# Two-layer decoder: retention, cross-attention, gated delta rule, expert layers

A Trainium2 kernel in Tile, and a series of changes to it. Each change is traced through the code, then its result is given.

The kernel keeps `x` in SBUF and passes it through attention, cross-attention and expert stages, with a gated delta-rule stage in pools `g1`, `g1w`, `g1l`, `g1d` and `g1p`. In that stage nine streams of generators are interleaved at build time by `scheduled`, which models engine times and PSUM banks and picks the next step by start time and stream rank. Per step, `conv` and `matrices` make `am` and `at`, `invert` turns 16 by 16 blocks into `tu` through the DRAM tiles `adram` and `tudram`, `delta` makes `mt`, `output` makes `og`, and `project` adds into `x`. The `need` and `set` steps order the emitted code. Semaphores follow tile accesses, and the slots of each tag are taken in the order of first writes in that code.

## The inputs

The reference program's inputs, by name, type and shape:

~~~text
x: float32 [32, 64, 256]
ctx_2048: float32 [32, 64, 256]
L0_attn_wq: float32 [2048, 256]
L0_attn_wk: float32 [512, 256]
L0_attn_wv: float32 [512, 256]
L0_attn_wo: float32 [256, 2048]
L0_xattn_w_in: float32 [192, 64]
L0_xattn_b_in: float32 [192]
L0_xattn_w_out: float32 [64, 64]
L0_xattn_b_out: float32 [64]
L0_xattn_w_ct: float32 [64, 64]
L0_xattn_b_ct: float32 [64]
L0_ffn_gate_w: float32 [256, 8]
L0_ffn_up_w: float32 [256, 1024]
L0_ffn_down_w: float32 [1024, 256]
L0_ffn_expert_weight: float32 [256, 256]
L0_ffn_ln_gamma: float32 [256]
L0_ffn_ln_beta: float32 [256]
L1_attn_w_qkv: float32 [256, 8192]
L1_attn_w_z: float32 [256, 4096]
L1_attn_w_b: float32 [256, 32]
L1_attn_w_a: float32 [256, 32]
L1_attn_conv_w: float32 [8192, 4]
L1_attn_dt_bias: float32 [32]
L1_attn_a_log: float32 [32]
L1_attn_norm_w: float32 [128]
L1_attn_w_out: float32 [4096, 256]
L1_xattn_gamma: float32 []
L1_ffn_gate_w: float32 [64, 256]
L1_ffn_w_gate: float32 [64, 96, 256]
L1_ffn_w_up: float32 [64, 96, 256]
L1_ffn_w_down: float32 [64, 256, 96]
~~~

## The kernel

This version passes the check below. Parts that the changes do not touch are left out, as marked.

~~~python
from contextlib import ExitStack
import numpy as np
import concourse.bass as bass
import concourse.tile as tile
from concourse import mybir
from concourse._compat import with_exitstack
FP = mybir.dt.float32
U8 = mybir.dt.uint8
BF = mybir.dt.bfloat16
I32 = mybir.dt.int32
AF = mybir.ActivationFunctionType
ALU = mybir.AluOpType
AX = mybir.AxisListType
PSUM = bass.MemoryType.PSUM
P = 128
B, S, D = 32, 64, 256
NT = B * S // P
NCH = 4
EPS = 1e-5
def pipelined(work, depth):
    work, active = iter(work), []
    while True:
        if len(active) < depth:
            active += [w for w in (next(work, None),) if w is not None]
        if not active:
            return
        for w in list(active):
            if next(w, w) is w:
                active.remove(w)
def scheduled(streams, banks, known):
    free, times, mode = {}, dict.fromkeys(known, 0.0), [""]
    rings = [([], n) for n in banks]
    class Item:
        def __init__(self, gen, rank):
            self.gen, self.rank, self.ready, self.held = gen, rank, 0.0, []
            self.advance()
        def advance(self):
            self.step = next(self.gen, None)
            while self.step and self.step[0] == "set":
                times[self.step[1]] = self.ready + (self.step[2] if len(self.step) > 2 else 0.0)
                self.step = next(self.gen, None)
        def start(self):
            engine, _, flags = (*self.step, "")[:3]
            t = max(self.ready, free.get(engine, 0.0))
            if engine == "pe" and ("t" in flags) != ("t" in mode[0]):
                t += 0.1
            ring, banks = rings["c" in flags]
            for k in range(flags.count("+")):
                if len(ring) + k >= banks:
                    held = ring[len(ring) + k - banks]
                    t = max(t, float("inf") if held is None else held)
            return t
        def run(self, t):
            engine, us, flags = (*self.step, "")[:3]
            free[engine] = t + us
            self.ready = t + us + (0.25 if engine == "pe" else 0.1)
            if engine == "pe":
                mode[0] = flags
            for _ in range(flags.count("+")):
                ring = rings["c" in flags][0]
                self.held.append((ring, len(ring)))
                ring.append(None)
            if "-" in flags:
                ring, k = self.held.pop(0)
                ring[k] = self.ready
            self.advance()
    lanes = [(iter(w), depth, []) for w, depth in streams]
    while True:
        again = True
        while again:
            again = False
            for rank, (work, depth, items) in enumerate(lanes):
                while len(items) < depth:
                    gen = next(work, None)
                    if gen is None:
                        break
                    items.append(Item(gen, rank))
                for it in list(items):
                    while it.step and it.step[0] == "need" and it.step[1] in times:
                        it.ready = max(it.ready, times[it.step[1]])
                        it.advance()
                        again = True
                    if it.step is None:
                        items.remove(it)
                        again = True
        live = [(it.start(), it) for _, _, items in lanes for it in items if it.step[0] != "need"]
        if not live:
            assert not any(items for _, _, items in lanes), "stuck"
            return
        t, first = min(live, key=lambda p: p[0])
        assert t < float("inf"), "no bank comes free"
        same = [(it.rank, k, s, it) for k, (s, it) in enumerate(live) if it.step[0] == first.step[0] and s <= t + 0.3]
        _, _, s, it = min(same, key=lambda p: p[:2])
        it.run(s)
@with_exitstack
def decoder_kernel(ctx: ExitStack, tc: tile.TileContext, d, out):
    nc = tc.nc
    const = ctx.enter_context(tc.tile_pool(name="const", bufs=1))
    xpool = ctx.enter_context(tc.tile_pool(name="xpool", bufs=1))
    small = ctx.enter_context(tc.tile_pool(name="small", bufs=4))
    def load(pool, src, shape, name, **kw):
        t = pool.tile(shape, FP, name=name, tag=kw.pop("tag", name), **kw)
        nc.sync.dma_start(out=t, in_=src)
        return t
    ident = load(const, d["c_ident"], [P, P], "ident")
    mhalf = const.tile([P, 32], FP, name="mhalf")
    nc.gpsimd.memset(mhalf, -0.5)
    ones = const.tile([P, P], FP, name="ones")
    nc.gpsimd.memset(ones, 1.0)
    x = xpool.tile([P, NT, D], FP, name="x")
    xsrc = d["x"].rearrange("(t p) f -> p t f", p=P)
    def load_x(c):
        nc.sync.dma_start(out=x[:, 4 * c : 4 * c + 4, :], in_=xsrc[:, 4 * c : 4 * c + 4, :])
    load_x(0)
    xT = [None] * NCH
    def make_xT(c, ps):
        xT[c] = xpool.tile([P, 2, 512], FP, name=f"xT{c}", tag=f"xT{c}")
        for half in range(2):
            pt = ps.tile([P, 512], FP, name="pt", tag="ps")
            for k in range(4):
                nc.tensor.transpose(
                    pt[:, k * P : (k + 1) * P], x[:, 4 * c + k, half * P : (half + 1) * P], ident
                )
            nc.scalar.copy(xT[c][:, half, :], pt)
    def layernorm(dst, src):
        n = len(src)
        mv = small.tile([P, n, 2], FP, name="mv", tag="mv")
        for i, s in enumerate(src):
            st = small.tile([P, 6], FP, name="st", tag="st")
            nc.vector.bn_stats(out=st, in_=s)
            nc.vector.bn_aggr(out=mv[:, i, :], in_=st)
        var = small.tile([P, n], FP, name="var", tag="var")
        nc.vector.tensor_scalar(var, mv[:, :, 1], EPS, None, ALU.add)
        rstd = small.tile([P, n], FP, name="rstd", tag="rstd")
# ... lines 135 to 139 left out
    def bcast(ap, n):
        return ap.unsqueeze(len(ap.shape)).to_broadcast([*ap.shape, n])
    def over(ap, n):
        return ap.unsqueeze(1).to_broadcast([ap.shape[0], n, *ap.shape[1:]])
    NE, FF, CAP, TOP, QW = 64, 96, 512, 8, D + 2
    NROW, NPAIR = NE * CAP, B * S * TOP
    queues = ctx.enter_context(tc.tile_pool(name="queues", bufs=1, space=bass.MemoryType.DRAM))
    xbuf = queues.tile([NROW + NPAIR, QW], FP, name="xbuf")
    xq = queues.tile([B * S, D], FP, name="xq")
    ybuf = queues.tile([NPAIR + 8 * P, D], FP, name="ybuf")
    scatters = {}
    def scatter(dst, rows, src, group):
        i = nc.gpsimd.indirect_dma_start(
            out=dst, out_offset=bass.IndirectOffsetOnAxis(ap=rows, axis=0), in_=src, in_offset=None
        ).ins
        tc.declare_no_dep(i, group=group, reason="distinct rows")
        tc.add_to_no_dep_group(group, i)
        scatters.setdefault(group, []).append(i)
    def gathered(load, group):
        for i in scatters.pop(group, ()):
            tc.add_manual_dep(
                load.ins, i.name, mybir.DependencyInfo(mybir.DependencyClass.Sync, mybir.DependencyReason.DATA),
                reason="rows of all scatters",
            )
    with tc.tile_pool(name="a0", bufs=1) as wp, tc.tile_pool(name="a0w", bufs=2) as sb, tc.tile_pool(
        name="a0p", bufs=8, space=PSUM
    ) as ps:
# ... lines 167 to 169 left out
        wq = wp.tile([P, 2, 8, 2, P], FP, name="wq")
# ... lines 171 to 178 left out
        zero = wp.tile([P, 8, QW], FP, name="zero")
# ... lines 180 to 197 left out
        def bank(name):
            return ps.tile([P, 512], FP, name=name, tag="ps")
        def values(c):
            yield "need", ("projected", c - 2)
            xT[c] = xpool.tile([P, 2, 512], FP, name=f"xT{c}", tag=f"xT{c}")
# ... lines 203 to 212 left out
            v[c] = sb.tile([P, 4, 512], FP, name="v", tag="v")
# ... lines 214 to 223 left out
        def rotated(c, w, dst):
            tmp, p2 = sb.tile([P, 2, 2, 512], FP, name="tmp", tag="tmp", bufs=3), []
            for half in range(2):
                yield "pe", 1.75, "+"
                p2.append(bank("pq"))
                for k in range(2):
                    nc.tensor.matmul(p2[half], w[:, k, half, :], xT[c][:, k, :], start=k == 0, stop=k == 1)
                yield "dve", 1.3, "-"
                nc.vector.tensor_tensor(tmp[:, half], over(p2[half], 2), cs, ALU.mult)
            yield "pool", 2.1
            nc.gpsimd.tensor_tensor(dst[:, 0, :], tmp[:, 0, 0], tmp[:, 1, 1], ALU.subtract)
            nc.gpsimd.tensor_tensor(dst[:, 1, :], tmp[:, 1, 0], tmp[:, 0, 1], ALU.add)
        def queries(c, kv, i):
            yield "need", ("xT", c)
            yield "need", ("heads", 4 * c + kv - 2)
            dst = qk[c, kv, i] = sb.tile([P, 2, 512], FP, name="qT", tag=f"qT{i}")
            yield from rotated(c, wq[:, :, 2 * kv + i], dst)
            yield "set", ("rope", c, kv, i)
        def keys(c, g):
            yield "need", ("xT", c)
            yield "need", ("heads", 4 * c + 2 * g - 3)
            dst = sb.tile([P, 2, 512], FP, name="kT", tag="kT", bufs=1)
            yield from rotated(c, wk[:, :, g], dst)
            for kv in (2 * g, 2 * g + 1):
                yield "sp", 1.4
                qk[c, kv, 2] = sb.tile([P, 2, 512], FP, name="kk", tag=f"kk{kv % 2}")
                for n in range(2):
                    nc.sync.dma_start(out=qk[c, kv, 2][halves[n]], in_=dst[halves[kv % 2]])
                yield "set", ("rope", c, kv, 2), 3.0
        def ropes(c):
            for g in range(2):
                yield keys(c, g)
                for kv in (2 * g, 2 * g + 1):
                    yield from (queries(c, kv, i) for i in range(2))
        def heads(c, kv):
# ... lines 259 to 261 left out
            sm = sb.tile([P, 4, 2, 2, 64], FP, name="sm", tag="sm")
# ... lines 263 to 283 left out
            if kv == 0:
                yield "need", ("projected", c - 1)
                oT[c] = sb.tile([P, 4, 16, 2, 64], FP, name="oT", tag="oT", bufs=1)
# ... lines 287 to 303 left out
        def output(c):
            yield "need", ("heads", 4 * c + 3)
            for k4 in range(4):
                yield "pe", 7.0, "+"
                py = ps.tile([P, D], FP, name="py", tag="ps")
                for h in range(16):
                    nc.tensor.matmul(
                        py, oT[c][:, k4, h].rearrange("p n s -> p (n s)"), wo[:, h, :],
                        start=h == 0, stop=h == 15,
                    )
                yield "dve", 0.45, "-"
                nc.vector.tensor_tensor(x[:, 4 * c + k4, :], py, x[:, 4 * c + k4, :], ALU.add)
            yield "set", ("projected", c)
            yield "dve", 4.0
            tiles = [x[:, 4 * c + k4, :] for k4 in range(4)]
            layernorm(tiles, tiles)
# ... lines 320 to 329 left out
    def softmax_attention(wp, sb, ps, prologue, epilogue, banded, after=None, extra=None):
        W = 192 if banded else 256
        lo = [64 * i if banded else 0 for i in range(2)]
        q32s, k32s, vas, mexts = [], [], [], []
        for i in range(3):
            q32s.append(wp.tile([P, 4, 256], FP, name=f"q32{i}"))
            k32s.append(wp.tile([P, 4, 256], FP, name=f"k32{i}"))
            vas.append(wp.tile([P, 2, 4, 160], FP, name=f"va{i}"))
# ... lines 338 to 340 left out
        for i in range(4):
            mexts.append(wp.tile([P, 2, P], FP, name=f"mext{i}"))
            nc.vector.memset(mexts[i], 0.0)
        one8 = wp.tile([P, 4, 32], FP, name="one8")
# ... lines 345 to 347 left out
        if banded:
            maskf = load(wp, d["c_band"], [P, 2 * W], "maskf")
            mask = wp.tile([P, 2 * W], BF, name="mask")
            identb = wp.tile([P, P], BF, name="identb")
# ... lines 352 to 354 left out
        def start(t):
            yield "need", ("pv", t - 3, 3)
            yield from prologue(t, q32s[t % 3], k32s[t % 3], vas[t % 3])
            yield "set", ("loaded", t), 3.0
        def unit(t, r):
# ... lines 360 to 364 left out
            if banded:
                sc = []
                for us in (0.55, 1.2):
                    yield "pe", us, "+"
                    sc.append(ps.tile([P, 2, 512], FP, name="sc", tag="sc", bufs=3))
# ... lines 370 to 373 left out
            else:
                yield "pe", 1.0, "++"
                sc = [ps.tile([P, 2, 512], FP, name="sc", tag="sc", bufs=3) for _ in range(2)]
# ... lines 377 to 395 left out
            pm = ps.tile([P, 2, P], FP, name="pm", tag="misc")
# ... lines 397 to 399 left out
            qb = sb.tile([P, 256], FP, name="qb", tag="qb")
# ... lines 401 to 404 left out
            sc = [ps.tile([P, 2, 512], FP, name="sc", tag="sc", bufs=3) for _ in range(2)]
# ... lines 406 to 415 left out
            eT = sb.tile([P, 4, 2, W], FP, name="eT", tag="eT", bufs=3)
# ... lines 417 to 432 left out
            if r == 0:
                sums[t] = ps.tile([P, 2, 256], FP, name="po", tag="po")
# ... lines 435 to 445 left out
        def finish(t):
            yield "need", ("pv", t, 3)
            yield "act", 0.6
            oe = sb.tile([P, 2, 256], FP, name="oe", tag="oe")
# ... lines 450 to 452 left out
            rs = sb.tile([P, 256], FP, name="rs", tag="rs")
            nc.vector.reciprocal(rs, oe[:, 1, :])
            yield "dve", 0.45
            o = sb.tile([P, 256], FP, name="o", tag="o")
# ... lines 457 to 459 left out
        def norm(t):
            xt = x[:, t, :]
            yield "dve", 0.95
            st = small.tile([P, 6], FP, name="st", tag="st")
            nc.vector.bn_stats(out=st, in_=xt)
            mv = small.tile([P, 2], FP, name="mv1", tag="mv1")
            nc.vector.bn_aggr(out=mv, in_=st)
            var = small.tile([P, 1], FP, name="var1", tag="var1")
            nc.vector.tensor_scalar(var, mv[:, 1:2], EPS, None, ALU.add)
            yield "pool", 0.7
            rstd = small.tile([P, 1], FP, name="rstd1", tag="rstd1")
# ... lines 471 to 473 left out
        def ended(t):
            yield from finish(t)
            yield from norm(t)
            yield "set", ("normed", t)
        def later(t):
            yield "need", ("normed", t)
            yield from after(t)
# ... lines 481 to 490 left out
    def quarters(dst, src):
        for ng in range(4):
            nc.sync.dma_start(
                out=dst[32 * ng : 32 * ng + 8, :, :],
                in_=src[32 * ng : 32 * ng + 32, :].rearrange("(r d) f -> d r f", d=8),
            )
    def va_heads(va, lt):
        return va[:, lt].rearrange("p g (r c) -> p g r c", c=40)[:, :, :, :8]
    ctxp = ctx.enter_context(tc.tile_pool(name="ctxp", bufs=2))
    with tc.tile_pool(name="x0", bufs=1) as wp, tc.tile_pool(name="x0w", bufs=2) as sb, tc.tile_pool(
        name="x0d", bufs=2, space=bass.MemoryType.DRAM
    ) as dp, tc.tile_pool(name="x0p", bufs=1, space=PSUM) as ps:
# ... lines 503 to 508 left out
        def prologue(t, q32, k32, va):
            ctxs[t] = load(ctxp, d["ctx"][t * P : (t + 1) * P, :], [P, 256], "ctx_t")
            xt = x[:, t, :]
            for i, dst in enumerate((q32, k32)):
                yield "pe", 0.45, "+c"
                pqk = ps.tile([P, 256], FP, name="pqk", tag="misc")
                nc.tensor.matmul(pqk, win[:, i, :], xt, start=True, stop=True)
                yield "act", 0.45, "-"
                qks = sb.tile([P, 256], FP, name="qks", tag=f"qks{i}")
                nc.scalar.activation(qks, pqk, AF.Identity, bias=bias[:, i : i + 1])
                yield "sp", 3.0
                qd = dp.tile([P, 256], FP, name="qd", tag=f"qd{i}")
# ... lines 521 to 523 left out
            pv = ps.tile([P, 2, P], FP, name="pv", tag="misc")
# ... lines 525 to 534 left out
        def epilogue(t, oT):
            xt = x[:, t, :]
            yield "pe", 0.45, "+c"
            py = ps.tile([P, 256], FP, name="py", tag="misc")
            nc.tensor.matmul(py, wout, oT, start=True, stop=True)
            yield "act", 0.45, "-"
            yr = sb.tile([P, 256], FP, name="yr", tag="yr")
            nc.scalar.activation(yr, py, AF.Relu, bias=bias[:, 2:3])
            yield "pool", 0.7
            y = sb.tile([P, 256], FP, name="y", tag="y")
            nc.gpsimd.tensor_tensor(y, yr, ctxs.pop(t), ALU.mult)
            yield "pe", 0.45, "+c"
            pc = ps.tile([P, 256], FP, name="pc", tag="misc")
# ... lines 548 to 551 left out
    with tc.tile_pool(name="f0", bufs=1) as wp, tc.tile_pool(name="f0w", bufs=2) as sb, tc.tile_pool(
        name="f0p", bufs=8, space=PSUM
    ) as ps:
        up = load(wp, d["up_w"].rearrange("(k p) e -> p k e", p=P), [P, 2, 1024], "up")
        down = load(wp, d["down_w"].rearrange("(k p) e -> p k e", p=P), [P, 8, D], "down")
        eg = wp.tile([P, 2, D + 8], FP, name="eg")
# ... lines 558 to 561 left out
        for c in range(NCH):
            make_xT(c, ps)
            hT = sb.tile([P, 8, 512], FP, name="hT", tag="hT")
            for f in range(8):
                ph = ps.tile([P, 512], FP, name="ph", tag="ps")
# ... lines 567 to 570 left out
                hr = sb.tile([P, 512], FP, name="hr", tag="hr")
# ... lines 572 to 574 left out
            for k4 in range(4):
                cols = slice(k4 * P, (k4 + 1) * P)
                pe = ps.tile([P, D + 8], FP, name="pe", tag="ps")
                for k in range(2):
                    nc.tensor.matmul(pe, xT[c][:, k, cols], eg[:, k, :], start=k == 0, stop=k == 1)
                py = ps.tile([P, D], FP, name="py", tag="ps")
                for f in range(8):
                    nc.tensor.matmul(py, hT[:, f, cols], down[:, f, :], start=f == 0, stop=f == 7)
                m8 = sb.tile([P, 8], FP, name="m8", tag="m8")
                nc.vector.max(out=m8, in_=pe[:, D : D + 8])
                sc = sb.tile([P, 1], FP, name="sc", tag="sc")
                nc.vector.tensor_tensor(sc, m8[:, 0:1], m8[:, 1:2], ALU.add)
                ye = sb.tile([P, D], FP, name="ye", tag="ye")
                nc.scalar.activation(ye, pe[:, :D], AF.Copy, scale=sc)
                y = sb.tile([P, D], FP, name="y", tag=f"y{k4}")
# ... lines 590 to 598 left out
    with tc.tile_pool(name="g1", bufs=1) as wp, tc.tile_pool(
        name="g1d", bufs=1, space=bass.MemoryType.DRAM
    ) as dp, tc.tile_pool(name="g1p", bufs=6, space=PSUM) as ps, ExitStack() as stage:
        def pstile(name):
            return ps.tile([P, 512], FP, name=name, tag="ps")
        id32 = load(wp, d["c_id32"], [P, 32], "id32")
        low = load(wp, d["c_low"], [P, S], "low")
        lvl = wp.tile([P, 16], U8, name="lvl")
        wmask = wp.tile([P, 2, 16, 16], U8, name="wmask")
        PITCH = 65 * S
        adram = [dp.tile([2, 2, 8, PITCH], FP, name=f"adram{i}") for i in range(3)]
        tudram = [dp.tile([2, 2, 2, 8, PITCH], FP, name=f"tudram{i}") for i in range(3)]
        gdram = dp.tile([16, NCH, 2, 4, 2, S], FP, name="gdram")
        gall = wp.tile([P, NT, 32], FP, name="gall")
        wo16 = [wp.tile([P, 2, 16, 16], FP, name=f"wo16{i}") for i in range(2)]
        xis = [[wp.tile([P, 8, 32], FP, name=f"xi{l}{i}") for i in range(2)] for l in range(2)]
# ... lines 615 to 621 left out
        half = wp.tile([P, 4], FP, name="half")
# ... lines 623 to 625 left out
        beta = wp.tile([P, NT, 32], FP, name="beta")
        with tc.tile_pool(name="g1l", bufs=1) as tmp:
# ... lines 628 to 631 left out
            zero = tmp.tile([P, 2 * PITCH // 4], FP, name="zero")
# ... lines 633 to 641 left out
            g = tmp.tile([P, NT, 32], FP, name="g")
            aa = tmp.tile([P, NT, 32], FP, name="aa")
            ab = tmp.tile([P, NT, 32], FP, name="ab")
            for t8 in range(2):
                pba = ps.tile([P, 8, 64], FP, name="pba", tag="ps")
# ... lines 647 to 671 left out
            gT = tmp.tile([32, NCH, 4, 2, S], FP, name="gTall")
            for c in range(NCH):
                pt = ps.tile([32, 4, P], FP, name="pgT", tag="ps")
# ... lines 675 to 684 left out
        sb = stage.enter_context(tc.tile_pool(name="g1w", bufs=2))
# ... lines 686 to 691 left out
        NS = len(steps)
        seqs = [slice(64 * n, 64 * n + 64) for n in range(2)]
        quads = [slice(32 * q, 32 * q + 32) for q in range(4)]
        def load_weights(kh):
            wqkv = sb.tile([P, 2, 4, P], FP, name="wqkv", tag="wqkv", bufs=3)
            for i, at, n in ((0, kh, 1), (1, 16 + kh, 1), (2, 32 + 2 * kh, 2)):
                nc.sync.dma_start(
                    out=wqkv[:, :, i : i + n, :].rearrange("p k n e -> p k (n e)"),
                    in_=wsrc[:, :, at * P : (at + n) * P],
                )
            wz = load(sb, zsrc[:, :, kh * 256 : (kh + 1) * 256], [P, 2, 256], "wz", bufs=3)
            wo = load(sb, osrc[:, 2 * kh : 2 * kh + 2, :], [P, 2, D], "wo", bufs=3)
            weights[kh] = wqkv, wz, wo
        def conv(s, i):
            kh, c = steps[s]
            first = i - i % 2
            if i == first:
                yield "need", ("done", s - 8)
                yield "need", ("value" if i else "matrices", s - 2)
                if i == c == 0:
                    load_weights(kh)
                name = "vv" if i else "kq"
                projected[s, i] = sb.tile([P, 2, 512], FP, name=name, tag=name)
# ... lines 715 to 720 left out
            pp = ps.tile([P, 512], FP, name="pp", tag="pc", bufs=2)
# ... lines 722 to 725 left out
            acc = sb.tile([P, 512], FP, name="acc", tag="acc", bufs=3)
            nc.scalar.activation(acc, pp, AF.Copy, scale=w[:, 3:4])
            yield "dve", 2.2, "-"
# ... lines 729 to 738 left out
        def decay(m):
            kh, c0 = steps[2 * m]
            yield "need", ("matrices", 2 * m - 3)
            de = sb.tile([P, 2, 8, S], FP, name="de", tag="de")
            for n in range(2):
                nc.sync.dma_start(
                    out=de[seqs[n]].rearrange("p c u i -> p c (u i)"),
                    in_=gdram[kh, c0 : c0 + 2, n].rearrange("c t h i -> c (t h i)")
                    .unsqueeze(0).to_broadcast([64, 2, 512]),
                )
            yield "sp", 4.0
            for j in range(2):
                yield "pool", 2.35
                c = c0 + j
                gj = gall.rearrange("p t (h k) -> p t k h", h=2)[:, 4 * c : 4 * c + 4, kh]
                d4 = de[:, j].rearrange("p (t h) i -> p t h i", h=2)
                nc.gpsimd.tensor_tensor(d4, d4, bcast(gj, S), ALU.subtract)
                nc.gpsimd.tensor_tensor(de[:, j], de[:, j], over(low, 8), ALU.add)
            yield "act", 3.6
            dflat = de.rearrange("p c u i -> p (c u i)")
            nc.scalar.activation(dflat, dflat, AF.Exp)
            decays[m] = de
            yield "set", ("decay", m)
        def matrices(s):
# ... lines 763 to 768 left out
            sq = sb.tile([P, 2, 512], FP, name="sq", tag="sq", bufs=1)
# ... lines 770 to 772 left out
            pn = ps.tile([P, 2, 4], FP, name="pn", tag="ps")
            for i in range(2):
                for k4 in range(4):
                    for q4 in range(4):
# ... lines 777 to 780 left out
                        )
            yield "dve", 0.95, "-"
            ssum = sb.tile([P, 2, 4], FP, name="ssum", tag="ssum", bufs=3)
            nc.vector.tensor_scalar(ssum, pn, 1e-6, None, ALU.add)
            tok = slice(4 * c, 4 * c + 4)
            cj = sb.tile([P, 4, 2], FP, name="cj", tag="cj", bufs=3)
            rk = sb.tile([P, 4], FP, name="rk", tag="rk", bufs=3)
# ... lines 788 to 791 left out
            eo = sb.tile([P, 4], FP, name="eo", tag="eo", bufs=8)
            nc.vector.tensor_scalar(eo, ssum[:, 0, :], 1e-6 * 128.0, None, ALU.mult)
            yield "need", ("decay", m)
            yield "pool", 2.1
            nk = sb.tile([P, 4], FP, name="nk", tag="nk", bufs=8)
            dj = decays[m][:, j]
            nc.gpsimd.tensor_tensor(dj, dj, bcast(cj.rearrange("p t h -> p (t h)"), S), ALU.mult)
            nc.gpsimd.tensor_tensor(nk, ssum[:, 1, :], half, ALU.pow)
            factors[s] = nk, eo
            yield "pe", 1.0, "+t"
            pk = ps.tile([P, 4, 2, S], FP, name="pk", tag="ps")
            for k4 in range(4):
                for n in range(2):
                    at0 = k4 * P + 64 * n
                    nc.tensor.matmul(
                        pk[seqs[n], k4, :, :], kq[:, 0, at0 : at0 + S], kq[:, :, at0 : at0 + S],
                        start=True, stop=True,
                    )
            yield "dve", 1.4, "-"
            am = sb.tile([P, 8, S], FP, name="am", tag="am", bufs=8)
            at = sb.tile([P, 8, S], FP, name="at", tag="at", bufs=8)
            for i, dst in enumerate((am, at)):
                nc.vector.tensor_tensor(
                    dst.rearrange("p (t h) i -> p t h i", h=2),
# ... lines 816 to 818 left out
            for n in range(2):
                nc.sync.dma_start(
                    out=adram[m % 3][j, n, :, : 64 * S].rearrange("u (r e) -> r u e", e=S), in_=am[seqs[n]]
                )
            tokens[s] = am, at
            yield "set", ("matrices", s)
            if j:
                yield "need", ("stored", m - 2)
                w = sb.tile([P, 16, 16], FP, name="w", tag="w")
                nc.sync.dma_start(
                    out=w,
                    in_=adram[m % 3].rearrange("c n u (b x) -> (c n u b) x", b=4)[:, : 16 * S]
# ... lines 831 to 834 left out
        def value(s):
            yield "need", ("conv", s, 2)
            yield "need", ("conv", s, 3)
            yield "need", ("matrices", s)
            yield "need", ("output", s - 4)
            vv, nk = projected.pop((s, 2)), factors[s][0]
            vs = sb.tile([P, 8, P], FP, name="vs", tag="vs", bufs=4)
            for gr in range(2):
                yield "pe", 0.5, "+"
                pv = ps.tile([P, 4, P], FP, name="pv", tag="ps")
                for u in range(4):
                    t = 2 * gr + u // 2
                    nc.tensor.transpose(pv[:, u, :], vv[:, u % 2, t * P : (t + 1) * P], ident)
                yield "act", 0.95, "-"
                for t2 in range(2):
                    t = 2 * gr + t2
                    nc.scalar.activation(
                        vs[:, 2 * t : 2 * t + 2, :], pv[:, 2 * t2 : 2 * t2 + 2, :], AF.Copy,
                        scale=nk[:, t : t + 1],
                    )
            values[s] = vs
            yield "set", ("value", s)
        def invert(m):
            yield "need", ("blocks", m)
            yield "need", ("done", 2 * m - 6)
            w = blocks.pop(m)
            tmp = sb.tile([P, 64], FP, name="wtmp", tag="wtmp")
            for j in range(1, 15):
                yield "dve", 0.64
                n = 15 - j
                t3 = tmp[:, : j * n].rearrange("p (x i) -> p x i", i=n)
                nc.vector.tensor_tensor(
                    t3, over(w[:, j, j + 1 :], j), bcast(w[:, :j, j], n), ALU.mult
                )
                nc.vector.tensor_tensor(w[:, :j, j + 1 :], w[:, :j, j + 1 :], t3, ALU.add)
            yield "dve", 1.0
            wo = wo16[m % 2]
            nc.vector.copy_predicated(wo[:, 0], wmask[:, 0], w.rearrange("p j i -> p i j"))
            nc.vector.copy_predicated(wo[:, 1], wmask[:, 1], w)
            for o in range(2):
                nc.sync.dma_start(
                    out=tudram[m % 3][o].rearrange("c n u (b x) -> (c n u b) x", b=4)[:, : 16 * S]
                    .rearrange("m (j e) -> m j e", e=S)[:, :, :16],
                    in_=wo[:, o],
                )
            yield "set", ("stored", m), 3.0
            for j in range(2):
                yield "need", ("stored", m)
                yield "need", ("done", 2 * m + j - 6)
                tu = sb.tile([P, 2, 8, 32], FP, name="tu", tag="tu", bufs=6)
                for o in range(2):
                    for q in range(4):
                        half = slice(32 * (q % 2), 32 * (q % 2) + 32)
                        nc.sync.dma_start(
                            out=tu[quads[q], o],
                            in_=tudram[m % 3][o, j, q // 2, :, : 64 * S].rearrange("u (r e) -> r u e", e=S)[half, :, half],
                        )
                inverses[2 * m + j] = tu
                yield "set", ("inverse", 2 * m + j), 5.0
        def gate(s, h):
            kh, c = steps[s]
            if h == 0:
                yield "need", ("done", s - 3)
                gates[s] = sb.tile([P, 2, 512], FP, name="z", tag="z", bufs=3)
            yield "pe", 1.75, "+"
            if h == c == 0:
                wo = weights[kh][2]
                nc.gpsimd.tensor_scalar(wo, wo, nw, -1.0, ALU.mult, ALU.mult)
            pz = pstile("pz")
            for k in range(2):
                nc.tensor.matmul(
                    pz, weights[kh][1][:, k, h * P : (h + 1) * P], xT[c][:, k, :], start=k == 0, stop=k == 1
                )
            yield "act", 0.65, "-"
            nc.scalar.activation(gates[s][:, h, :], pz, AF.Silu)
            if h:
                yield "set", ("gate", s)
        def delta(s):
            kh, c = steps[s]
            yield "need", ("inverse", s)
            yield "need", ("output", s - 3)
            am, at = tokens.pop(s)
            tu = inverses.pop(s)
            T, U = tu[:, 0], tu[:, 1]
            def per_block(dst, lhsT, rhs):
                for u in range(8):
                    for q, rows in enumerate(quads):
                        w = lhsT[rows, u]
                        if w.shape[-1] == S:
                            w = w[:, 32 * (q % 2) : 32 * (q % 2) + 32]
                        nc.tensor.matmul(dst[rows, u], w, rhs[rows, u], start=True, stop=True)
            def units(name, n):
                return ps.tile([P, 8, n], FP, name=name, tag="ps")
            xi = [xis[l][s % 2] for l in range(2)]
            yield "pe", 1.03, "+t"
            px = units("px", 16)
            per_block(px, am, T[:, :, :16])
            yield "dve", 0.3, "-"
            nc.vector.copy_predicated(xi[0][:, :, :16], over(lvl, 8), px)
            yield "pe", 1.03, "+t"
            pt = units("ptu", 16)
            per_block(pt, U, xi[0][:, :, :16])
            yield "act", 0.3, "-"
            nc.scalar.copy(T[:, :, :16], pt)
            yield "pe", 1.3, "++t"
            px, pm = units("px2", 32), units("pm", S)
            for u in range(8):
                for q, rows in enumerate(quads):
                    if q % 2 == 0:
                        nc.tensor.matmul(px[quads[q + 1], u], am[rows, u, 32:], T[rows, u], start=True, stop=True)
                    nc.tensor.matmul(pm[rows, u], T[rows, u], at[rows, u], start=True, stop=True)
            yield "dve", 0.45
            nc.vector.tensor_copy(xi[1][quads[1]], px[quads[1]])
            yield "act", 0.4, "-"
            nc.scalar.copy(xi[1][quads[3]], px[quads[3]])
            yield "act", 0.6, "-"
            mt = outs[s] = sb.tile([P, 8, S], FP, name="mt", tag="mt", bufs=3)
            nc.scalar.copy(mt, pm)
            yield "pe", 0.67, "+t"
            pm = units("pm2", 32)
            for u in range(8):
                for n in range(2):
                    nc.tensor.matmul(
                        pm[quads[2 * n], u], xi[1][seqs[n], u], mt[seqs[n], u, 32:], start=True, stop=True
                    )
            yield "dve", 0.45
            nc.vector.tensor_copy(mt[quads[0], :, 32:], pm[quads[0]])
            yield "act", 0.4, "-"
            nc.scalar.copy(mt[quads[2], :, 32:], pm[quads[2]])
            yield "set", ("weights", s)
        def output(s):
            yield "need", ("weights", s)
            yield "need", ("gate", s)
            yield "need", ("done", s - 2)
            yield "need", ("value", s)
            mt, vs, eo = outs.pop(s), values.pop(s), factors.pop(s)[1]
            yield "pe", 1.2, "++t"
            po = [ps.tile([P, 8, S], FP, name="po", tag="ps") for _ in range(2)]
            for u in range(8):
                for n in range(2):
                    for dv in seqs:
                        nc.tensor.matmul(
                            po[n][dv, u % 2 * 4 + u // 2, :], vs[seqs[n], u, dv], mt[seqs[n], u, :],
                            start=True, stop=True,
                        )
            og = sb.tile([P, 8, 2, S], FP, name="og", tag="og")
            sq = sb.tile([P, 8, 2, S], FP, name="osq", tag="osq", bufs=1)
            z = gates.pop(s).rearrange("p h (t n i) -> p (h t) n i", t=4, n=2)
            for n in range(2):
                yield "act", 0.65
                nc.scalar.activation(sq[:, :, n, :], po[n], AF.Square)
                yield "dve", 0.72, "-"
                nc.vector.tensor_tensor(og[:, :, n, :], po[n], z[:, :, n, :], ALU.mult)
            yield "pe", 0.65, "+t"
            pso = ps.tile([P, 8], FP, name="pso", tag="ps")
            for u in range(8):
                tok = sq[:, u].rearrange("p n i -> p (n i)")
                for q4 in range(4):
                    rows = slice(32 * q4, 32 * q4 + 32)
                    nc.tensor.matmul(pso[rows, u : u + 1], tok[:, rows], ones[:, 0:1], start=True, stop=True)
            yield "dve", 0.25, "-"
            var = sb.tile([P, 2, 4], FP, name="gvar", tag="gvar", bufs=3)
            nc.vector.scalar_tensor_tensor(
                var, pso.rearrange("p (h t) -> p h t", h=2), 1.0 / 128.0, over(eo, 2), ALU.mult, ALU.add
            )
            yield "pool", 1.65
            ro = sb.tile([P, 8], FP, name="ro", tag="ro", bufs=3)
            nc.gpsimd.tensor_tensor(ro, var.rearrange("p h t -> p (h t)"), mhalf[:, :8], ALU.pow)
            projected[s] = og, ro
            yield "set", ("output", s)
        def project(s, t2):
            kh, c = steps[s]
            yield "need", ("output", s)
            og, ro = projected[s]
            won = weights[kh][2]
            for t in (2 * t2, 2 * t2 + 1):
                yield "pe", 0.88, "+"
                py = ps.tile([P, 2, D], FP, name="py", tag="ps")
                for h in range(2):
                    nc.tensor.matmul(
                        py[:, h, :], og[:, 4 * h + t].rearrange("p n i -> p (n i)"), won[:, h, :],
                        start=True, stop=True,
                    )
                xt = x[:, 4 * c + t, :]
                yield "act", 0.5
                y1 = sb.tile([P, D], FP, name="y1", tag="y1", bufs=3)
                nc.scalar.activation(y1, py[:, 1, :], AF.Copy, scale=ro[:, 4 + t : 5 + t])
                yield "dve", 0.46, "-"
                nc.vector.scalar_tensor_tensor(xt, py[:, 0, :], ro[:, t : t + 1], xt, ALU.mult, ALU.add)
                yield "pool", 0.7
                nc.gpsimd.tensor_tensor(xt, xt, y1, ALU.add)
            left[s] = left.get(s, 2) - 1
            if not left[s]:
                yield "set", ("done", s)
        def convs():
            for m in range(-2, NS // 2):
                for s in (2 * m + 2, 2 * m + 3):
                    if 0 <= s < NS:
                        yield from (conv(s, 2), conv(s, 3))
                for s in (2 * m + 4, 2 * m + 5):
                    if s < NS:
                        yield from (conv(s, 0), conv(s, 1))
        each = range(NS)
        scheduled(
            [
                ((output(s) for s in each), 1),
                ((matrices(s) for s in each), 2),
                ((value(s) for s in each), 1),
                ((delta(s) for s in each), 2),
                ((decay(m) for m in range(NS // 2)), 1),
                ((project(s, t2) for s in each for t2 in range(2)), 2),
                (convs(), 2),
                ((invert(m) for m in range(NS // 2)), 1),
                ((gate(s, h) for s in each for h in range(2)), 1),
            ],
            (6, 2), [(key, s) for s in range(-8, 0) for key in ("done", "matrices", "value", "output", "stored")],
# ... lines 1051 to 1058 left out
    with tc.tile_pool(name="x1", bufs=1) as wp, tc.tile_pool(name="x1w", bufs=2) as sb, tc.tile_pool(
        name="x1p", bufs=1, space=PSUM
    ) as ps:
        gamma = load(wp, d["xgamma"].to_broadcast([P, 1]), [P, 1], "xgamma")
        def prologue(t, q32, k32, va):
            rows = d["ctx"][t * P : (t + 1) * P, :]
            yield "sp", 6.0
            ctx_t = load(ctxp, rows, [P, 256], "ctx_t")
            quarters(k32, rows)
            quarters(q32, xq[t * P : (t + 1) * P, :])
            yield "pe", 0.25, "+c"
            pv = ps.tile([P, 2, P], FP, name="pv", tag="misc")
# ... lines 1071 to 1075 left out
        def epilogue(t, o):
            xt = x[:, t, :]
            yield "dve", 0.5
            nc.vector.scalar_tensor_tensor(xt, o, gamma, xt, ALU.mult, ALU.add)
        gw = load(wp, d["moe_gate"].rearrange("(k p) e -> p k e", p=P), [P, 2, NE], "gw")
# ... lines 1081 to 1084 left out
        runs = [wp.tile([P, NE], FP, name=f"run{i}") for i in range(2)]
        nc.vector.memset(runs[0], 0.0)
        rows = {}
        def send(t):
            yield "need", ("placed", t)
            xs, place = rows.pop(t)
            for k in range(TOP):
                yield "pool", 2.0
                nc.gpsimd.tensor_copy(xs[:, k, :D], x[:, t, :])
                scatter(xbuf, place[:, k : k + 1], xs[:, k, :], "queued")
            yield "set", ("sent", t)
        def route(t):
            yield "pe", 0.25, "+c"
            pt = ps.tile([P, 2, P], FP, name="pt", tag="misc")
# ... lines 1099 to 1101 left out
            xt = sb.tile([P, 2, P], FP, name="xt", tag="xt")
            nc.scalar.copy(xt, pt)
            yield "pe", 0.5, "+c"
            pl = ps.tile([P, NE], FP, name="pl", tag="misc")
            for k in range(2):
                nc.tensor.matmul(pl, xt[:, k, :], gw[:, k, :], start=k == 0, stop=k == 1)
            def row(name, n=NE):
                return sb.tile([P, n], FP, name=name, tag=name)
# ... lines 1110 to 1123 left out
            pp = ps.tile([P, NE], FP, name="pp", tag="misc")
# ... lines 1125 to 1138 left out
            own8, place = (sb.tile([P, TOP, NE], FP, name="own8", tag="own8"),
                           sb.tile([P, TOP], I32, name="place", tag="place", bufs=4))
# ... lines 1141 to 1144 left out
            xs = sb.tile([P, TOP, QW], FP, name="xs", tag="xs", bufs=3)
# ... lines 1146 to 1157 left out
    with tc.tile_pool(name="m1", bufs=1) as wp, tc.tile_pool(name="m1w", bufs=2) as sb, tc.tile_pool(
        name="m1p", bufs=8, space=PSUM
    ) as ps:
# ... lines 1161 to 1164 left out
        def expert(e):
# ... lines 1166 to 1176 left out
            xe = sb.tile([P, 4, QW], FP, name="xe", tag="xe", bufs=6)
            gathered(nc.sync.dma_start(out=xe, in_=src), "queued")
            yield
            xeT = sb.tile([P, 2, CAP], FP, name="xeT", tag="xeT", bufs=3)
            for half in range(2):
                pt = ps.tile([P, CAP], FP, name="pt", tag="ps")
# ... lines 1183 to 1188 left out
            pg = ps.tile([FF, CAP], FP, name="pg", tag="ps")
            pu = ps.tile([FF, CAP], FP, name="pu", tag="ps")
# ... lines 1191 to 1193 left out
            hT = sb.tile([FF, CAP], FP, name="hT", tag="hT", bufs=3)
# ... lines 1195 to 1197 left out
            ye = sb.tile([P, 4, D], FP, name="ye", tag="ye", bufs=3)
            for a2 in range(2):
                py = ps.tile([P, 2, D], FP, name="py", tag="ps")
# ... lines 1201 to 1216 left out
        for t2 in range(NT // 2):
            tiles = [x[:, t, :] for t in (2 * t2, 2 * t2 + 1)]
            for t, xt in zip((2 * t2, 2 * t2 + 1), tiles):
                yk = sb.tile([P, TOP, D], FP, name="yk", tag="yk", bufs=6)
# ... lines 1221 to 1228 left out
def _constants():
# ... lines 1230 to 1243 left out
    return {
        "c_ident": np.eye(P, dtype=f),
        "c_cs": np.concatenate([np.tile(np.cos(fr), (1, 8)), np.tile(np.sin(fr), (1, 8))], 1).astype(f),
        "c_decay": decay.reshape(4, 2, 2, S, S).transpose(3, 0, 2, 1, 4)[np.tile(q, 2)].reshape(P, 16 * S).astype(f),
# ... lines 1248 to 1250 left out
        "c_lvl": np.tile(p[:, None] % 32 >= 16, (1, 16)).astype(f),
        "c_wmask": np.tile(wmask.reshape(1, 512), (P, 1)).astype(f),
        "c_wid": np.tile(np.eye(16, dtype=f).reshape(1, 256), (P, 2)),
# ... lines 1254 to 1260 left out
def _arrays(i):
    i = {k: np.asarray(v) for k, v in i.items()}
    def twice(w):
        z = np.zeros((P, P), w.dtype)
        z[:64, :64] = w
        z[64:, 64:] = w
        return z
    def pairs(w):
        return w.transpose(4, 0, 2, 1, 3).reshape(D, -1)
    win, bin_ = i["L0_xattn_w_in"], i["L0_xattn_b_in"]
    a = {
# ... lines 1272 to 1280 left out
        "xbias": np.stack(
            [np.tile(b, 2) for b in (bin_[:64], bin_[64:128], i["L0_xattn_b_out"], i["L0_xattn_b_ct"])], 1
        ),
        "bvrow": np.tile(bin_[128:], 2)[None],
# ... lines 1285 to 1305 left out
def _program(arrays):
    import concourse.bacc as bacc
    nc = bacc.Bacc("TRN2", target_bir_lowering=False, num_devices=1)
    aps = {
        k: nc.dram_tensor(f"in_{k}_dram", a.shape, mybir.dt.from_np(a.dtype), kind="ExternalInput").ap()
        for k, a in arrays.items()
    }
    out = nc.dram_tensor("out_0_dram", (B * S, D), FP, kind="ExternalOutput").ap()
    with tile.TileContext(nc) as tc:
        decoder_kernel(tc, aps, out)
    return nc
def kernel(**inputs):
    from concourse.bass_utils import run_bass_kernel_spmd as run
    arrays = _arrays(inputs)
    nc = _program(arrays)
    r = run(nc, [{f"in_{k}_dram": a for k, a in arrays.items()}], core_ids=[0])
    return r.results[0]["out_0_dram"].reshape(B, S, D)
~~~

## The check

Each version is built for the chip and then run in the instruction-level simulator with its race detector on. The run must end, and the outputs must be finite and agree with the reference within bounds. A version can fail by a data race (a PSUM bank conflict among them), a semaphore race, a deadlock, NaN or inf, wrong values, a read of memory that it has not written, or a refusal by the build. The simulator fills memory that was never written with NaN and refuses most reads of bytes that still belong to an earlier tile. Tile gives a tile its slot at its first write; tiles of one tag take their slots in the order in which the code first writes them, while other ready work may be reordered; a deadlock over slots is found when the kernel is built.

## Change 1, to the kernel above

~~~diff
--- before.py
+++ after.py
@@ -28,6 +28,8 @@
             if next(w, w) is w:
                 active.remove(w)
 def scheduled(streams, banks, known):
+    busy = {}
+    log = []
     free, times, mode = {}, dict.fromkeys(known, 0.0), [""]
     rings = [([], n) for n in banks]
     class Item:
@@ -52,6 +54,8 @@
             return t
         def run(self, t):
             engine, us, flags = (*self.step, "")[:3]
+            busy[engine] = busy.get(engine, 0) + us
+            lo_=dict(self.gen.gi_frame.f_locals); log.append((t, us, engine, flags, self.gen.__name__, lo_.get('s', lo_.get('t', lo_.get('m'))), lo_.get('r')))
             free[engine] = t + us
             self.ready = t + us + (0.25 if engine == "pe" else 0.1)
             if engine == "pe":
@@ -823,7 +827,6 @@
             tokens[s] = am, at
             yield "set", ("matrices", s)
             if j:
-                yield "need", ("stored", m - 2)
                 w = sb.tile([P, 16, 16], FP, name="w", tag="w")
                 nc.sync.dma_start(
                     out=w,
@@ -912,7 +915,6 @@
         def delta(s):
             kh, c = steps[s]
             yield "need", ("inverse", s)
-            yield "need", ("output", s - 3)
             am, at = tokens.pop(s)
             tu = inverses.pop(s)
             T, U = tu[:, 0], tu[:, 1]
@@ -965,7 +967,6 @@
         def output(s):
             yield "need", ("weights", s)
             yield "need", ("gate", s)
-            yield "need", ("done", s - 2)
             yield "need", ("value", s)
             mt, vs, eo = outs.pop(s), values.pop(s), factors.pop(s)[1]
             yield "pe", 1.2, "++t"
@@ -1040,14 +1041,14 @@
                 ((output(s) for s in each), 1),
                 ((matrices(s) for s in each), 2),
                 ((value(s) for s in each), 1),
+                ((project(s, t2) for s in each for t2 in range(2)), 2),
                 ((delta(s) for s in each), 2),
                 ((decay(m) for m in range(NS // 2)), 1),
-                ((project(s, t2) for s in each for t2 in range(2)), 2),
                 (convs(), 2),
+                ((gate(s, h) for s in each for h in range(2)), 1),
                 ((invert(m) for m in range(NS // 2)), 1),
-                ((gate(s, h) for s in each for h in range(2)), 1),
             ],
-            (6, 2), [(key, s) for s in range(-8, 0) for key in ("done", "matrices", "value", "output", "stored")],
+            (6, 2), [(key, s) for s in range(-8, 0) for key in ("done", "matrices", "value", "output")],
         )
         for c in range(NCH):
             tiles = [x[:, 4 * c + k4, :] for k4 in range(4)]
~~~

It records engine times in `scheduled`, removes the waits on `stored`, `output` and `done` in `matrices`, `delta` and `output`, drops `stored` from the known keys, and reorders the streams. Two things are to be checked: whether `output` can fill a two-slot `og` without waiting on a `project` read that is itself blocked, and whether slots of `w` and `mt` always come free without those waits.

`gate(s, 0)` keeps `yield "need", ("done", s - 3)` and `output(s)` needs that gate, so only `og` of s - 2 and s - 1 are held when a new one is filled. It waits for `project(s - 2)`. The next bank user, `pso`, reads `sq`, and `output(s + 1)` needs `done` of s - 2 through its gate, so `og` blocks no `py`.

The two `w` slots are freed by vector work in `invert`, which takes no bank. `mt` has three slots, and that of s - 3 is freed by the `po` matmuls of `output(s - 3)`. `delta(s)` now needs only `inverse(s)`, whose `tu` load needs `done` of s - 6; `gate(s - 3)` needs the same event. Among ready PE steps `scheduled` takes the stream listed first, and `delta` stands ahead of `gate`, so `delta(s)` can be emitted before `output(s - 3)`, and no `need` forbids it any more.

Then `mt` of s waits for the slot of s - 3. `pm2` reads `mt[seqs[n], u, 32:]`, so it waits for `mt`. `po` of s - 3, also tag `ps`, is first written after `pm2`. Only `po` frees the slot, and the circle is closed.

Verdict: it deadlocks.

Result: the version deadlocked.

~~~text
DeadlockException: Deadlock detected!
Tile ctx_t_33883 (needed by I-33884, InstDMACopy from kernel.py::107) is waiting for a slot of tag 'ctx_t' (without tag= or offset=, a tile's tag is its name) of pool 'ctxp' (bufs=2); all of that tag's slots are held by ctx_t_33842, ctx_t_33857.
Tile wz_14662 (needed by I-14663, InstDMACopy from kernel.py::107) is waiting for a slot of tag 'wz' (without tag= or offset=, a tile's tag is its name) of pool 'g1w' (bufs=3); all of that tag's slots are held by wz_11414, wz_13444, wz_9898.
Tile de_13394 (needed by I-13395, InstDMACopy from kernel.py::748) is waiting for a slot of tag 'de' (without tag= or offset=, a tile's tag is its name) of pool 'g1w' (bufs=2); all of that tag's slots are held by de_11395, de_12228.
[cut]
~~~

## Change 2, to the kernel above

~~~diff
--- before.py
+++ after.py
@@ -936,13 +936,15 @@
             per_block(pt, U, xi[0][:, :, :16])
             yield "act", 0.3, "-"
             nc.scalar.copy(T[:, :, :16], pt)
-            yield "pe", 1.3, "++t"
-            px, pm = units("px2", 32), units("pm", S)
+            yield "pe", 1.6, "++t"
+            px = units("px2", 32)
             for u in range(8):
-                for q, rows in enumerate(quads):
-                    if q % 2 == 0:
-                        nc.tensor.matmul(px[quads[q + 1], u], am[rows, u, 32:], T[rows, u], start=True, stop=True)
-                    nc.tensor.matmul(pm[rows, u], T[rows, u], at[rows, u], start=True, stop=True)
+                for n in range(2):
+                    nc.tensor.matmul(
+                        px[quads[2 * n + 1], u], am[quads[2 * n], u, 32:], T[quads[2 * n], u], start=True, stop=True
+                    )
+            pm = units("pm", S)
+            per_block(pm, T, at)
             yield "dve", 0.45
             nc.vector.tensor_copy(xi[1][quads[1]], px[quads[1]])
             yield "act", 0.4, "-"
@@ -950,7 +952,7 @@
             yield "act", 0.6, "-"
             mt = outs[s] = sb.tile([P, 8, S], FP, name="mt", tag="mt", bufs=3)
             nc.scalar.copy(mt, pm)
-            yield "pe", 0.67, "+t"
+            yield "pe", 0.8, "+t"
             pm = units("pm2", 32)
             for u in range(8):
                 for n in range(2):
@@ -965,10 +967,9 @@
         def output(s):
             yield "need", ("weights", s)
             yield "need", ("gate", s)
-            yield "need", ("done", s - 2)
             yield "need", ("value", s)
             mt, vs, eo = outs.pop(s), values.pop(s), factors.pop(s)[1]
-            yield "pe", 1.2, "++t"
+            yield "pe", 1.0, "++t"
             po = [ps.tile([P, 8, S], FP, name="po", tag="ps") for _ in range(2)]
             for u in range(8):
                 for n in range(2):
@@ -997,7 +998,7 @@
             nc.vector.scalar_tensor_tensor(
                 var, pso.rearrange("p (h t) -> p h t", h=2), 1.0 / 128.0, over(eo, 2), ALU.mult, ALU.add
             )
-            yield "pool", 1.65
+            yield "pool", 1.05
             ro = sb.tile([P, 8], FP, name="ro", tag="ro", bufs=3)
             nc.gpsimd.tensor_tensor(ro, var.rearrange("p h t -> p (h t)"), mhalf[:, :8], ALU.pow)
             projected[s] = og, ro
@@ -1040,12 +1041,12 @@
                 ((output(s) for s in each), 1),
                 ((matrices(s) for s in each), 2),
                 ((value(s) for s in each), 1),
+                ((project(s, t2) for s in each for t2 in range(2)), 2),
                 ((delta(s) for s in each), 2),
                 ((decay(m) for m in range(NS // 2)), 1),
-                ((project(s, t2) for s in each for t2 in range(2)), 2),
                 (convs(), 2),
+                ((gate(s, h) for s in each for h in range(2)), 1),
                 ((invert(m) for m in range(NS // 2)), 1),
-                ((gate(s, h) for s in each for h in range(2)), 1),
             ],
             (6, 2), [(key, s) for s in range(-8, 0) for key in ("done", "matrices", "value", "output", "stored")],
         )
~~~

It splits the `px2` and `pm` matmuls in `delta` into two loops, removes the `done` wait from `output`, changes time estimates and reorders the streams. Two things are to be checked: whether the two slots of `og` come free through `project` without a circular wait, and whether the split loops write the same products to the same quadrants of `px` and `pm`.

`output(s)` needs `gate(s)`, and `gate(s, 0)` needs `done` of s - 3, so only `og` of s - 2 and s - 1 can still hold slots. A third `og` waits for the `py` matmuls of `project(s - 2)` and meanwhile keeps two `po` banks. `pso` reads `sq`, which comes from `po` alone, so the `ps` order moves on. `output(s + 1)` needs `done` of s - 2 through `gate(s + 1)`, so no second pair of `po` joins the wait. Four of six banks stay in use for others, `py` gets one, and `og` comes free. `delta` keeps its wait on `output` of s - 3, which covers the three `mt` slots.

The old loop wrote `px` for q = 0 and 2 into `quads[q + 1]`; the new one uses `2 * n` and `2 * n + 1`, the same pairs. In `per_block(pm, T, at)` the last dimension of `T[rows, u]` is 32, not `S`, so nothing is sliced and the operands are the old ones. Each matmul has `start=True, stop=True` on its own columns and quadrant. The Trainium skill's page "PSUM — Partial Sum Buffer" says that starting a group clears bits, not data, so order does not matter.

Verdict: it passes the check.

Result: the version passed the check.

## Change 3, to the kernel above

~~~diff
--- before.py
+++ after.py
@@ -28,6 +28,8 @@
             if next(w, w) is w:
                 active.remove(w)
 def scheduled(streams, banks, known):
+    busy = {}
+    log = []
     free, times, mode = {}, dict.fromkeys(known, 0.0), [""]
     rings = [([], n) for n in banks]
     class Item:
@@ -52,6 +54,8 @@
             return t
         def run(self, t):
             engine, us, flags = (*self.step, "")[:3]
+            busy[engine] = busy.get(engine, 0) + us
+            lo_=dict(self.gen.gi_frame.f_locals); log.append((t, us, engine, flags, self.gen.__name__, lo_.get('s', lo_.get('t', lo_.get('m'))), lo_.get('r')))
             free[engine] = t + us
             self.ready = t + us + (0.25 if engine == "pe" else 0.1)
             if engine == "pe":
@@ -86,6 +90,7 @@
         live = [(it.start(), it) for _, _, items in lanes for it in items if it.step[0] != "need"]
         if not live:
             assert not any(items for _, _, items in lanes), "stuck"
+            [print("LOG %.2f %.2f %s %s %s %s %s" % l) for l in sorted(log, key=lambda l: l[0])]; print("MODEL", {k: round(v) for k, v in free.items()}, {k: round(v) for k, v in busy.items()})
             return
         t, first = min(live, key=lambda p: p[0])
         assert t < float("inf"), "no bank comes free"
@@ -823,7 +828,6 @@
             tokens[s] = am, at
             yield "set", ("matrices", s)
             if j:
-                yield "need", ("stored", m - 2)
                 w = sb.tile([P, 16, 16], FP, name="w", tag="w")
                 nc.sync.dma_start(
                     out=w,
@@ -912,7 +916,6 @@
         def delta(s):
             kh, c = steps[s]
             yield "need", ("inverse", s)
-            yield "need", ("output", s - 3)
             am, at = tokens.pop(s)
             tu = inverses.pop(s)
             T, U = tu[:, 0], tu[:, 1]
@@ -965,7 +968,6 @@
         def output(s):
             yield "need", ("weights", s)
             yield "need", ("gate", s)
-            yield "need", ("done", s - 2)
             yield "need", ("value", s)
             mt, vs, eo = outs.pop(s), values.pop(s), factors.pop(s)[1]
             yield "pe", 1.2, "++t"
@@ -1040,14 +1042,14 @@
                 ((output(s) for s in each), 1),
                 ((matrices(s) for s in each), 2),
                 ((value(s) for s in each), 1),
+                ((project(s, t2) for s in each for t2 in range(2)), 2),
                 ((delta(s) for s in each), 2),
                 ((decay(m) for m in range(NS // 2)), 1),
-                ((project(s, t2) for s in each for t2 in range(2)), 2),
                 (convs(), 2),
+                ((gate(s, h) for s in each for h in range(2)), 1),
                 ((invert(m) for m in range(NS // 2)), 1),
-                ((gate(s, h) for s in each for h in range(2)), 1),
             ],
-            (6, 2), [(key, s) for s in range(-8, 0) for key in ("done", "matrices", "value", "output", "stored")],
+            (6, 2), [(key, s) for s in range(-8, 0) for key in ("done", "matrices", "value", "output")],
         )
         for c in range(NCH):
             tiles = [x[:, 4 * c + k4, :] for k4 in range(4)]
~~~

It logs and prints the modelled schedule in `scheduled`, removes the `stored`, `output` and `done` waits in `matrices`, `delta` and `output`, and reorders the streams. Two things are to be checked: whether the slots of `og`, `mt` and `w` come free without a circular wait, and whether the frame lookups and the format string are valid for every generator and log entry.

`og` of s waits for `project(s - 2)`, because `gate(s, 0)` needs `done` of s - 3. `pso` reads `sq`, not `og`, so bank order passes on to `py`. `w` of m waits for `invert(m - 2)`, which is vector work and DMAs without banks. `mt` has `bufs=3`, and the slot of s - 3 comes free with the `po` matmuls of `output(s - 3)`. That output needs `gate(s - 3)`, eighth of nine streams and started by `done` of s - 6. `delta(s)`, fifth, needs only `inverse(s)`, which also rests on `done` of s - 6. With PE steps of both ready, the rank in `scheduled` emits `delta` first, and no `need` now keeps `delta(s)` behind `output(s - 3)`.

`nc.scalar.copy(mt, pm)` of s thus waits for `output(s - 3)`. The matmuls into `pm2` read that `mt`, so `pm2` is not written. `po` of s - 3 shares tag `ps` and is written later in the code, so it may not pass `pm2`. It alone frees the slot, which closes the circle.

The logging is valid: `gi_frame` exists while a generator is suspended, and seven fields meet seven conversions. The build stops on the `mt` slots.

Verdict: it deadlocks.

Result: the version deadlocked.

~~~text
DeadlockException: Deadlock detected!
Tile ctx_t_33883 (needed by I-33884, InstDMACopy from kernel.py::108) is waiting for a slot of tag 'ctx_t' (without tag= or offset=, a tile's tag is its name) of pool 'ctxp' (bufs=2); all of that tag's slots are held by ctx_t_33842, ctx_t_33857.
Tile wz_14662 (needed by I-14663, InstDMACopy from kernel.py::108) is waiting for a slot of tag 'wz' (without tag= or offset=, a tile's tag is its name) of pool 'g1w' (bufs=3); all of that tag's slots are held by wz_11414, wz_13444, wz_9898.
Tile de_13394 (needed by I-13395, InstDMACopy from kernel.py::749) is waiting for a slot of tag 'de' (without tag= or offset=, a tile's tag is its name) of pool 'g1w' (bufs=2); all of that tag's slots are held by de_11395, de_12228.
[cut]
~~~

## Change 4, on top of change 2

~~~diff
--- before.py
+++ after.py
@@ -998,7 +998,7 @@
             nc.vector.scalar_tensor_tensor(
                 var, pso.rearrange("p (h t) -> p h t", h=2), 1.0 / 128.0, over(eo, 2), ALU.mult, ALU.add
             )
-            yield "pool", 1.05
+            yield "pool", 1.65
             ro = sb.tile([P, 8], FP, name="ro", tag="ro", bufs=3)
             nc.gpsimd.tensor_tensor(ro, var.rearrange("p h t -> p (h t)"), mhalf[:, :8], ALU.pow)
             projected[s] = og, ro
@@ -1041,12 +1041,12 @@
                 ((output(s) for s in each), 1),
                 ((matrices(s) for s in each), 2),
                 ((value(s) for s in each), 1),
-                ((project(s, t2) for s in each for t2 in range(2)), 2),
                 ((delta(s) for s in each), 2),
                 ((decay(m) for m in range(NS // 2)), 1),
+                ((project(s, t2) for s in each for t2 in range(2)), 2),
                 (convs(), 2),
+                ((invert(m) for m in range(NS // 2)), 1),
                 ((gate(s, h) for s in each for h in range(2)), 1),
-                ((invert(m) for m in range(NS // 2)), 1),
             ],
             (6, 2), [(key, s) for s in range(-8, 0) for key in ("done", "matrices", "value", "output", "stored")],
         )
~~~

It restores the 1.65 pool estimate in `output` and the earlier stream order, with `project` after `decay` and `gate` last, while `output` still has no `done` wait. Two things are to be checked: whether `project` can always release the `og` slot that a later `output` needs under this order, and whether its `py` tiles get `ps` banks while `po` tiles hold theirs.

`project` is now the sixth stream. Rank only chooses between steps of one engine that can start within 0.3 of each other; the `need` edges are those of the version it starts from. The streams ahead run out of permitted work: `delta` stops at `output` of s - 3, `output` at its gate and so at `done` of s - 3, and `matrices` behind `conv` at `done` of s - 8. `project` is then chosen, in step order at depth 2, so `project(s - 2)` is emitted ahead of `project(s)`. Its `py` matmuls read `og` of s - 2 and free the slot. The 1.65 estimate changes modelled times alone.

`output(s)` holds two `po` banks while its `og` waits. `output(s + 1)` cannot add two more, since `gate(s + 1)` needs `done` of s - 2. Four of the six `ps` banks remain. Their users drain into `ssum`, `xi`, `T`, `vs` (four slots, `output` of s - 4), `mt` (three, `output` of s - 3), `am` and `at` (eight, `done` of s - 8), and `z` (three, `done` of s - 3), none of which waits for the stalled `og`. `pso` reads `sq`. So `py` gets its banks and drains into `y1` and `x`.

Verdict: it passes the check.

Result: the version passed the check.

## Change 5, to the kernel above

~~~diff
--- before.py
+++ after.py
@@ -873,21 +873,21 @@
             nc.vector.copy_predicated(wo[:, 1], wmask[:, 1], w)
             for o in range(2):
                 nc.sync.dma_start(
-                    out=tudram[m % 3][o].rearrange("c n u (b x) -> (c n u b) x", b=4)[:, : 16 * S]
+                    out=tudram[m % 2][o].rearrange("c n u (b x) -> (c n u b) x", b=4)[:, : 16 * S]
                     .rearrange("m (j e) -> m j e", e=S)[:, :, :16],
                     in_=wo[:, o],
                 )
             yield "set", ("stored", m), 3.0
             for j in range(2):
                 yield "need", ("stored", m)
-                yield "need", ("done", 2 * m + j - 6)
-                tu = sb.tile([P, 2, 8, 32], FP, name="tu", tag="tu", bufs=6)
+                yield "need", ("done", 2 * m + j - 4)
+                tu = sb.tile([P, 2, 8, 32], FP, name="tu", tag="tu", bufs=4)
                 for o in range(2):
                     for q in range(4):
                         half = slice(32 * (q % 2), 32 * (q % 2) + 32)
                         nc.sync.dma_start(
                             out=tu[quads[q], o],
-                            in_=tudram[m % 3][o, j, q // 2, :, : 64 * S].rearrange("u (r e) -> r u e", e=S)[half, :, half],
+                            in_=tudram[m % 2][o, j, q // 2, :, : 64 * S].rearrange("u (r e) -> r u e", e=S)[half, :, half],
                         )
                 inverses[2 * m + j] = tu
                 yield "set", ("inverse", 2 * m + j), 5.0
@@ -1040,12 +1040,12 @@
                 ((output(s) for s in each), 1),
                 ((matrices(s) for s in each), 2),
                 ((value(s) for s in each), 1),
+                ((project(s, t2) for s in each for t2 in range(2)), 2),
                 ((delta(s) for s in each), 2),
                 ((decay(m) for m in range(NS // 2)), 1),
-                ((project(s, t2) for s in each for t2 in range(2)), 2),
                 (convs(), 2),
+                ((gate(s, h) for s in each for h in range(2)), 1),
                 ((invert(m) for m in range(NS // 2)), 1),
-                ((gate(s, h) for s in each for h in range(2)), 1),
             ],
             (6, 2), [(key, s) for s in range(-8, 0) for key in ("done", "matrices", "value", "output", "stored")],
         )
~~~

It rotates `tudram` over two buffers, gives `tu` four slots, makes each `tu` load wait for `done` four steps back, and reorders the streams. Two things are to be checked: whether stores into `tudram[m % 2]` follow all loads that `invert` of `m - 2` made from it, and whether the four `tu` slots and the nearer `done` wait leave no circular wait.

`invert` is a stream of depth 1, so its code for m begins after all of m - 2, including the 2 × 2 × 4 = 16 loads from `tudram[m % 2]`. The two stores of m write that same DRAM tile, and tracked accesses make them wait for those loads to complete. That wait is needed, since the Trainium skill's page "DMA: Bandwidth & Descriptors" gives no completion order to DMAs on one queue. Store and load of one m use the same index, and 0 and 1 are among the indices of the kernel above, with unchanged views. The buffer is therefore reused safely.

`tu` of s takes the slot of s - 4. Its load follows `done` of s - 4, which `project` sets after `output(s - 4)`, which needs `weights` from `delta(s - 4)`. Every reader of the old `tu` thus stands earlier in the code, and four slots suffice. `done` of 2m - 3 rests on `inverse` of 2m - 3, made by `invert(m - 2)`, already finished. `matrices` waits for `stored` of m - 2 and `delta` for `output` of s - 3. All these waits point to lower steps, so the reordered streams leave no circle.

Verdict: it passes the check.

Result: the version passed the check.
